# A change to a kernel

A Trainium2 kernel in Tile for eight cores. Each change is traced through the code before it is run; then its result is given, and at the end why.

## The inputs

From the reference program:

~~~python
kernel_name = 'mk_recurrent_d2_jaxref_r8_7eacc9'
~~~

The reference program's inputs, by name, type and shape, before any split over the cores:

~~~text
L0_attn_x: bfloat16 [4, 512, 128]
L0_attn_Wq: bfloat16 [128, 128]
L0_attn_Wk: bfloat16 [128, 128]
L0_attn_Wv: bfloat16 [128, 128]
L0_attn_Wo: bfloat16 [128, 128]
L0_attn_bo: bfloat16 [128]
L0_attn_wk_comp: bfloat16 [16]
L0_attn_wv_comp: bfloat16 [16]
L0_attn_pe: bfloat16 [16, 128]
L0_attn_Wg: bfloat16 [128, 3]
L0_attn_bg: bfloat16 [3]
L0_ffn_W1: bfloat16 [8, 128, 512]
L0_ffn_b1: bfloat16 [8, 512]
L0_ffn_W2: bfloat16 [8, 512, 128]
L0_ffn_b2: bfloat16 [8, 128]
L0_ffn_Wr: bfloat16 [128, 8]
L0_ffn_br: bfloat16 [8]
L1_attn_ln_w: bfloat16 [128]
L1_attn_ln_b: bfloat16 [128]
L1_attn_W_qkv: bfloat16 [128, 384]
L1_attn_b_qkv: bfloat16 [384]
L1_attn_W_proj: bfloat16 [128, 128]
L1_attn_b_proj: bfloat16 [128]
L1_ffn_gate_w: bfloat16 [128, 8]
L1_ffn_gate_b: bfloat16 [8]
L1_ffn_w1: bfloat16 [8, 128, 512]
L1_ffn_b1: bfloat16 [8, 512]
L1_ffn_w2: bfloat16 [8, 512, 128]
L1_ffn_b2: bfloat16 [8, 128]
~~~

## The kernel

This version passes the check below. Parts that the changes do not touch are left out, as marked.

~~~python
import contextlib
import functools
import ml_dtypes
import numpy as np
import concourse.bass as bass
import concourse.tile as tile
from concourse import mybir
from concourse.libnrt import (
    PhysicalAddress,
    get_dma_mask_from_physical,
    logical_to_physical_core_id,
)
F32 = mybir.dt.float32
BF = mybir.dt.bfloat16
U32 = mybir.dt.uint32
AF = mybir.ActivationFunctionType
ALU = mybir.AluOpType
AX = mybir.AxisListType
BIG = 1.0e30
SCALE = float(1.0 / np.sqrt(8.0))
EPS = 1e-5
GROUPS = [list(range(8))]
ACT_SET = 6
def input_shard_spec():
    return {"L0_attn_x": (("core_a", "core_b"), None, None)}
def _bf(a):
    return np.ascontiguousarray(a.astype(ml_dtypes.bfloat16))
@functools.cache
def _tables():
    inv = 1.0 / 10000.0 ** (np.arange(4, dtype=np.float32) * 2.0 / 8)
# ... lines 31 to 33 left out
    for half in range(2):
        pos = np.concatenate([(1 - half) * 256 + np.arange(256), half * 256 + np.arange(256)])
        ang = pos[:, None].astype(np.float32) * inv[None, :]
        C, S = np.cos(ang), np.sin(ang)
        cs.append(np.concatenate([C.T[f_of_d], S.T[f_of_d]], axis=1))
        r = np.arange(32)[:, None]
        mk = np.zeros((32, 8, 96), np.float32)
        kk = np.arange(64)[None, :]
        n = np.arange(32)[None, :]
        for j in range(8):
            ok = (kk <= r + 32) & (kk > r)
# ... lines 45 to 49 left out
        mask.append(np.tile(mk.reshape(32, 768), (4, 1)))
        stab.append(half * 256 + 32 * np.arange(8)[None, :] + (d % 32)[:, None])
    ang = np.arange(512)[:, None].astype(np.float32) * inv[None, :]
    trig = np.concatenate([np.cos(ang), np.sin(ang)], axis=1).reshape(4, 128, 8).transpose(1, 0, 2)
    ident = np.eye(128, dtype=np.float32)
# ... lines 55 to 58 left out
    A = np.zeros((128, 4, 112), np.float32)
    for i in range(4):
        for j in range(4):
            A[32 * i + 3 * j + 0, j, 0:64] = 1
            A[32 * i + 3 * j + 1, j, 64:96] = 1
            A[32 * i + 3 * j + 2, j, 96:112] = 1
    c4 = np.arange(4)[None, :]
    hm = (((d % 32) // 8)[:, None] == c4).astype(np.float32)
    em = ((d % 32)[:, None] == (8 * c4 + 8) % 32).astype(np.float32)
    fm = (f_of_d[:, None] == c4).astype(np.float32)
    ind = ((d // 16)[:, None] == np.arange(8)[None, :]).astype(np.float32)
    ind16 = (d[:, None] == (d % 16)[None, :]).astype(np.float32)
    com_a = np.concatenate([ident, ind16, hm, fm, ind, trig.reshape(128, 32)], axis=1)
    com_b = np.concatenate([rep, A.reshape(128, 448)], axis=1)
    cneg = np.tile((-1e-30 * (np.arange(8) + 1))[None, :], (128, 1))
    iota8 = np.tile(np.arange(8)[None, :], (128, 1))
    kk16 = np.tile((np.arange(16) % 8)[None, :], (128, 1))
    com_f32 = np.concatenate([cneg, iota8, kk16, hm, em, ident[:, 0:8]], axis=1)
    half_f32 = np.stack([np.concatenate([com_f32, t], axis=1) for t in stab]).astype(np.float32)
    return _bf(np.stack(cs)), _bf(np.stack(mask)), half_f32, _bf(com_a), _bf(com_b)
def _ranks(arm):
    base = arm.logical - arm.logical % 8
    phys = [logical_to_physical_core_id(base + q, arm.node_id_4, trn_type="TRN2") for q in range(8)]
    return arm.logical % 8, phys
def _target(arm, rank):
    me, phys = _ranks(arm)
    pa = PhysicalAddress.from_phys(phys[rank], node_id=arm.node_id_4)
    return dict(
        pid=pa.pnc,
        routing_id=pa.rid,
        dma_engine_mask=get_dma_mask_from_physical(int(arm) % 128, phys[rank]),
    )
def kernel(tc, ins, outs):
    nc = tc.nc
    out = outs[0]
    v, sc, g, te = nc.vector, nc.scalar, nc.gpsimd, nc.tensor
    cs_np, mask_np, half_f32_np, com_a_np, com_b_np = _tables()
    t_cs = nc.inline_tensor(cs_np, name="t_cs")
    t_mask = nc.inline_tensor(mask_np, name="t_mask")
    t_half_f32 = nc.inline_tensor(half_f32_np, name="t_half_f32")
    t_com_a = nc.inline_tensor(com_a_np, name="t_com_a")
    t_com_b = nc.inline_tensor(com_b_np, name="t_com_b")
    pid = nc.partition_id()
    half = pid % 2
    sb_cm = tc.sbuf_pool(name="sb", bufs=1)
    with sb_cm as sb:
        cnt = [0]
        pools = {}
        def T(shape, dt=BF, name=None):
            cnt[0] += 1
            return sb.tile(list(shape), dt, name=f"{name or 't'}_{cnt[0]}")
        def psum(tag):
            def alloc(shape, dt=F32):
                cnt[0] += 1
                return pools[tag].tile(list(shape), dt, name=f"{tag}_{cnt[0]}", tag=tag)
            return alloc
        PS, PF, ACC = psum("ps"), psum("pf"), psum("acc")
        EP, RP, OX, FB = psum("ep"), psum("rp"), psum("ox"), psum("ff")
        def mm(o, l, r, start, stop, chk=False):
            return te.matmul(o, l, r, start=start, stop=stop, skip_group_check=not chk)
        x_in = ins["L0_attn_x"]
        xr = T([128, 4, 128], BF, "x")
        nc.sync.dma_start(out=xr[:], in_=x_in[0, :, :].rearrange("(t p) d -> p t d", p=128))
        com = T([128, 304], BF, "com")
        sc.dma_start(out=com[:], in_=t_com_a[:, :])
        sc.add_instruction(
            mybir.InstLoadActFuncSet(
                name=nc.get_next_instruction_name(), act_func_set_id=ACT_SET, ins=[], outs=[]
            )
        )
        ident = com[:, 0:128]
        ind16 = com[:, 128:256]
        hm = com[:, 256:260]
        fm = com[:, 260:264]
        ind = com[:, 264:272]
        trig = com[:, 272:304].rearrange("p (t f) -> p t f", t=4)
        W3 = T([128, 384], BF, "W3")
        nc.sync.dma_start(out=W3[:, 128:256], in_=ins["L0_attn_Wk"][:, :])
        nc.sync.dma_start(out=W3[:, 0:128], in_=ins["L0_attn_Wq"][:, :])
        cst = T([128, 1024], BF, "cst")
        nc.sync.dma_start(out=cst[:], in_=t_cs[bass.ds(half, 1), :, :].squeeze(0))
        Ct, St = cst[:, 0:512], cst[:, 512:1024]
        hf = T([128, 56], F32, "hf")
        nc.sync.dma_start(out=hf[:], in_=t_half_f32[bass.ds(half, 1), :, :].squeeze(0))
        cneg, iota8, kk16 = hf[:, 0:8], hf[:, 8:16], hf[:, 16:32]
        hm32, em32, id8, spos = hf[:, 32:36], hf[:, 36:40], hf[:, 40:48], hf[:, 48:56]
        sc.dma_start(out=W3[:, 256:384], in_=ins["L0_attn_Wv"][:, :])
        W1s, W2s = [], []
        for L in range(2):
            W1s.append(T([128, 8, 512], BF, f"w1_{L}"))
            W2s.append(T([128, 8, 4, 128], BF, f"w2_{L}"))
        def load_w(L, n1, n2):
            for hh in range(2):
                es = slice(4 * hh, 4 * hh + 4)
                nc.sync.dma_start(out=W1s[L][:, es, :], in_=ins[n1][es, :, :].rearrange("e p h -> p e h"))
            for hh in range(2):
                es = slice(4 * hh, 4 * hh + 4)
                nc.sync.dma_start(
                    out=W2s[L][:, es, :, :], in_=ins[n2][es, :, :].rearrange("e (p c) d -> p e c d", c=4)
                )
        wkv = T([128, 2], BF, "wkv")
        v.memset(wkv[:], 0.0)
        pe = T([128, 128], BF, "pe")
        v.memset(pe[:], 0.0)
        rowb = T([128, 400], BF, "rowb")
        v.memset(rowb[:], 0.0)
        b1t = T([128, 8, 4], BF, "b1t")
        b1p = T([128, 512], BF, "b1p")
        v.memset(b1p[:], 0.0)
        g.dma_start(out=wkv[0:16, 0:1], in_=ins["L0_attn_wk_comp"][:].unsqueeze(1))
        g.dma_start(out=wkv[0:16, 1:2], in_=ins["L0_attn_wv_comp"][:].unsqueeze(1))
        Wgr = T([128, 11], BF, "Wgr")
        g.dma_start(out=Wgr[:, 0:3], in_=ins["L0_attn_Wg"][:, :])
        g.dma_start(out=Wgr[:, 3:11], in_=ins["L0_ffn_Wr"][:, :])
        g.dma_start(out=rowb[0:1, 0:3], in_=ins["L0_attn_bg"][:].unsqueeze(0))
        g.dma_start(out=rowb[0:1, 3:11], in_=ins["L0_ffn_br"][:].unsqueeze(0))
        g.dma_start(out=pe[0:16, :], in_=ins["L0_attn_pe"][:, :])
        g.dma_start(out=b1p[0:8, :], in_=ins["L0_ffn_b1"][:, :])
        comb = T([128, 576], BF, "comb")
        nc.sync.dma_start(out=comb[:], in_=t_com_b[:, :])
        rep = comb[:, 0:128]
        Aseg = comb[:, 128:576].rearrange("p (j k) -> p j k", j=4)
        msk2 = T([128, 8, 112], BF, "msk2")
        nc.sync.dma_start(
            out=msk2[:, :, 0:96],
            in_=t_mask[bass.ds(half, 1), :, :].squeeze(0).rearrange("p (j k) -> p j k", j=8),
        )
        load_w(0, "L0_ffn_W1", "L0_ffn_W2")
        nc.sync.dma_start(out=b1t[:], in_=ins["L0_ffn_b1"].rearrange("e (p c) -> p e c", c=4))
        b2pad = T([128, 128], BF, "b2pad")
        g.memset(b2pad[:], 0.0)
        g.dma_start(out=b2pad[0:8, :], in_=ins["L0_ffn_b2"][:, :])
        g.dma_start(out=rowb[0:1, 16:144], in_=ins["L0_attn_bo"][:].unsqueeze(0))
        Wo = T([128, 128], BF, "Wo")
        nc.sync.dma_start(out=Wo[:], in_=ins["L0_attn_Wo"][:, :])
        xo = T([128, 2, 128], BF, "xo")
        nc.sync.dma_start(
            out=xo[:],
            in_=x_in[0, bass.ds(half * 256, 256), :].rearrange("(t p) d -> p t d", p=128),
        )
        Wqkv = T([128, 384], BF, "Wqkv")
        nc.sync.dma_start(out=Wqkv[:], in_=ins["L1_attn_W_qkv"][:, :])
        load_w(1, "L1_ffn_w1", "L1_ffn_w2")
        Wp = T([128, 128], BF, "Wp")
        nc.sync.dma_start(out=Wp[:], in_=ins["L1_attn_W_proj"][:, :])
        lnwb = T([128, 2], BF, "lnwb")
        bqk = T([128, 2], BF, "bqk")
        bv = T([1, 128], BF, "bv")
        gw = T([128, 8], BF, "gw")
        gb = T([128, 8], BF, "gb")
        b1o = T([128, 512], BF, "b1o")
        b2o = T([128, 128], BF, "b2o")
        onerow = ident[:, 0:1].to_broadcast([128, 128])
        rwp = T([128, 2, 128], BF, "rwp")
        v.memset(rwp[:], 0.0)
        xcs = T([128, 128], BF, "xcs")
        v.memset(xcs[:], 0.0)
        wvp = T([128, 128], BF, "wvp")
        v.memset(wvp[:], 0.0)
        Vw = T([64, 8, 16, 9], BF, "Vw")
        v.memset(Vw[:, :, :, 8:9], 1.0)
        Vcs = T([128, 16, 18], BF, "Vcs")
        v.memset(Vcs[:], 0.0)
        v.memset(Vcs[64:96, :, 8:9], 1.0)
        v.memset(Vcs[96:128, :, 17:18], 1.0)
        negm0 = [T([128, 4, 32], BF, "negm0") for _ in range(2)]
        for t in range(2):
            v.memset(negm0[t][:], 0.0)
        V1 = T([128, 4, 16, 9], BF, "V1")
        negm1 = T([128, 2, 4, 4, 32], BF, "negm1")
        wpad = T([128, 2, 128], BF, "wpad")
        every = [T([128, 7, 128], BF, "every") for _ in range(2)]
        for t in range(2):
            v.memset(every[t][:], 0.0)
        zoth = T([128, 256], BF, "zoth")
        cc_cm = tc.collective(
            replica_groups=GROUPS, shared_outs=[zoth[:], every[0][:], every[1][:]], sems=3
        )
        cc = cc_cm.__enter__()
        def rsqrt(var, rows, scale=1.0, bias=EPS, sgn=-0.5, name="rs"):
            l = T([128, rows], F32, name + "l")
            bt = T([128, 1], F32, name + "b")
            v.memset(bt[:], bias)
            sc.activation(l[:], var, AF.Ln, scale=scale, bias=bt[:])
            r = T([128, rows], F32, name)
            sc.activation(r[:], l[:], AF.Exp, scale=sgn)
            return r, l
        W3s = T([128, 256], BF, "W3s")
        w3p = W3[:, 0:256].rearrange("p (a two) -> p a two", two=2)
        w3sp = W3s[:].rearrange("p (a two) -> p a two", two=2)
        w1a, w2a = W1s[0], W2s[0]
        w1v = w1a[:].rearrange("p e (q c) -> p e q c", c=4)
        Wl = T([128, 384], BF, "Wl")
        bcol = T([128, 2], F32, "bcol")
        bqm = T([128, 4], F32, "bqm")
        x1 = T([128, 2, 128], F32, "x1")
        xnT = T([128, 512], BF, "xnT")
        def l0():
            mv = T([128, 4, 2], F32, "mv")
            xn = T([128, 4, 128], BF, "xn")
            for t in range(4):
                st6 = T([128, 6], F32, "st6")
                v.bn_stats(st6[:], xr[:, t, :])
                v.bn_aggr(mv[:, t, :], st6[:])
            rstd, _ = rsqrt(mv[:, :, 1], 4, name="rstd0")
            v.tensor_scalar(w3sp[:, :, 0], w3p[:, :, 1], -1.0, None, ALU.mult)
            v.tensor_copy(w3sp[:, :, 1], w3p[:, :, 0])
            wcx = PS([128, 2])
            mm(wcx[:], ind16, wkv[:], True, True)
            wblk = T([128, 2, 8], F32, "wblk")
            v.tensor_tensor(
                wblk[:],
                ind.unsqueeze(1).to_broadcast([128, 2, 8]),
                wcx[:].unsqueeze(2).to_broadcast([128, 2, 8]),
                ALU.mult,
            )
            for t in range(4):
                v.tensor_scalar(
                    xn[:, t, :], xr[:, t, :], mv[:, t, 0:1], rstd[:, t : t + 1], ALU.subtract, ALU.mult
                )
            RT = T([128, 4, 72], BF, "RT")
            v.tensor_tensor(
                RT[:, :, 0:64].rearrange("p t (f b) -> p t f b", f=8),
# ... lines 282 to 297 left out
            G = T([128, 8, 4, 8], BF, "G")
# ... lines 299 to 337 left out
            kcs = T([128, 48], BF, "kcs")
            v.tensor_scalar(kcs[:, 0:32], ckf[:], pecs[:], None, ALU.add)
            qsb = T([128, 1], BF, "qsb")
            v.tensor_copy(qsb[:], qsum[:])
# ... lines 342 to 347 left out
            im8 = T([128, 8], F32, "im8")
            v.max(im8[:], imps[:])
            ix8 = T([128, 8], U32, "ix8")
            v.max_index(ix8[:], im8[:], imps[:])
# ... lines 352 to 354 left out
            qT = T([128, 256], BF, "qT")
            v.tensor_tensor(qT[:], q12[:, 0, :], q12[:, 1, :], ALU.add)
            qk_s = T([128, 2, 512], BF, "k12")
            pos = T([128, 2, 8], F32, "pos")
            v.scalar_tensor_tensor(
# ... lines 360 to 363 left out
                ALU.mult,
                ALU.add,
            )
            v.tensor_tensor(qk_s[:, 0, :], kps[:, 0, :], Ct, ALU.mult)
            v.tensor_tensor(qk_s[:, 1, :], kps[:, 1, :], St, ALU.mult)
            kT = T([128, 512], BF, "kT")
            v.tensor_tensor(kT[:], qk_s[:, 0, :], qk_s[:, 1, :], ALU.add)
            kall = T([128, 8, 112], BF, "kall")
            hT = T([128, 8, 4, 256], BF, "hT0")
# ... lines 373 to 378 left out
            for i in range(2):
                idx = g.value_load(ix8[0:1, i : i + 1], min_val=0, max_val=31)
                cols.append((idx * 16 + (1 - half) * 256) % 512)
            g.tensor_scalar(qbd[:, :, 3, :], qv, hm32[:, 3:4], None, ALU.mult)
            for i in range(2):
                g.tensor_copy(
# ... lines 385 to 403 left out
            g.memset(wpad[:], 0.0)
            def ups(*chunks, on="A", pool=None):
                for ch in chunks:
                    e, c2 = divmod(ch, 2)
# ... lines 408 to 421 left out
                    for k in range(2):
# ... lines 423 to 425 left out
                        else:
                            v.tensor_scalar(ho[:, k, :], hp[:, k, :], bias, 0.0, ALU.add, ALU.max)
            sc.activation(kall[:, :, 64:96], kcs[:, 0:32].unsqueeze(1).to_broadcast([128, 8, 32]), AF.Copy)
            ups(0, 1)
            for c in range(1, 3):
                sc.activation(qbd[:, :, c, :], qv, AF.Copy, scale=hm32[:, c : c + 1])
            v.tensor_tensor(
                msk2[:, :, 96:112],
# ... lines 434 to 438 left out
            v.tensor_copy(kall[:, :, 32:64], kT[:, 256:512].rearrange("p (j k) -> p j k", j=8))
            v.tensor_scalar(qbd[:, :, 0, :], qv, hm32[:, 0:1], None, ALU.mult)
            def down(t, eh, pool):
                yp = pool([128, 4, 128])
# ... lines 443 to 459 left out
            def vproj0(hh):
                vp = ACC([64, 4, 128])
                for k in range(4):
                    j = 4 * hh + k
                    mm(vp[:, k, :], xnT[:, 224 + 32 * j : 288 + 32 * j], W3[:, 256:384], True, True)
                sc.activation(
                    Vw[:, 4 * hh : 4 * hh + 4, :, 0:8],
                    vp[:].rearrange("p j (h d) -> p j h d", h=16),
                    AF.Copy,
                )
# ... lines 470 to 486 left out
            def rmax(t, i):
                v.tensor_reduce(
                    R4[t][:, i, :, :],
                    rps[t][i][:].rearrange("p j (s k) -> p j s k", k=16),
                    AX.X,
                    ALU.max,
                )
            def mneg(t):
                R = R4[t]
                M3 = T([128, 4, 4, 3], F32, "M3")
                v.tensor_reduce(M3[:, :, :, 0:1], R[:, :, :, 0:4], AX.X, ALU.max)
                v.tensor_reduce(M3[:, :, :, 1:2], R[:, :, :, 4:6], AX.X, ALU.max)
                v.tensor_copy(M3[:, :, :, 2:3], R[:, :, :, 6:7])
                v.tensor_scalar(
# ... lines 501 to 503 left out
                    -1.0,
                    ALU.max,
                    ALU.mult,
                )
            def ntr(t):
                nTp = ACC([128, 128], BF)
                te.transpose(nTp[:], negm0[t][:].rearrange("p i r -> p (i r)"), ident)
                return nTp
            def ncopy(nTp):
                nT = T([128, 128], BF, "nT")
                v.tensor_copy(nT[:], nTp[:])
                return nT
# ... lines 516 to 532 left out
            def l0_exp(t, tps):
                PT = T([112, 4, 4, 4, 32], BF, "PT")
                for i in range(4):
                    sc.activation(
                        PT[:, i, :, :, :].rearrange("p c j q -> p j c q"),
                        tps[i][:].rearrange("p j (c q) -> p j c q", c=4),
                        AF.Exp,
                        scale=SCALE,
                    )
                return PT
# ... lines 543 to 572 left out
            def l0_norm(t, ow, ocs):
                den = T([128, 3, 16], F32, "den")
                ocv = ocs[:].rearrange("p h (s k) -> p s h k", s=2)
                v.tensor_scalar(den[:, 0:2, :], ocv[:, :, :, 8], 1e-30, None, ALU.max)
                v.tensor_scalar(den[:, 2, :], ow[:, :, 8], 1e-30, None, ALU.max)
                v.reciprocal(den[:], den[:])
                v.tensor_tensor(
# ... lines 580 to 592 left out
            def l0_add(o3):
                o01 = T([128, 128], BF, "o01")
                fl = o3[:].rearrange("p s h d -> p s (h d)")
                v.tensor_tensor(o01[:], fl[:, 0], fl[:, 1], ALU.add)
                v.tensor_tensor(o01[:], o01[:], fl[:, 2], ALU.add)
                return o01
            def l0_proj(t, o01):
                oTp = PS([128, 128], BF)
                te.transpose(oTp[:], o01[:], ident)
                v.tensor_copy(oT[:, 128 * t : 128 * t + 128], oTp[:])
                s0 = PS([128, 128])
                mm(s0[:], onerow, rowb[:, 16:144], True, False)
                mm(s0[:], oT[:, 128 * t : 128 * t + 128], Wo[:], False, True)
                return s0
            ups(2, pool=ACC)
            sr = T([128, 2, 8], F32, "sr")
            v.tensor_tensor(sr[:], lgs[:, :, 3:11], cneg.unsqueeze(1).to_broadcast([128, 2, 8]), ALU.max)
            glg = T([128, 2, 3], F32, "glg")
            v.tensor_copy(glg[:], lgs[:, :, 0:3])
            m8 = T([128, 2, 8], F32, "m8")
            for t in range(2):
                v.max(m8[:, t, :], sr[:, t, :])
            gmx = T([128, 2], F32, "gmx")
            v.reduce_max(gmx[:], glg[:], axis=AX.X)
# ... lines 617 to 624 left out
            rex = T([128, 2, 8], F32, "rex")
            sc.activation(rex[:], rd[:], AF.Exp)
            gex = T([128, 2, 3], F32, "gex")
            sc.activation(gex[:], glg[:], AF.Exp)
            vcp = ACC([128, 128])
            mm(vcp[:], xcs[:], W3[:, 256:384], True, False)
# ... lines 631 to 634 left out
            vproj0(1)
            ups(3, 4, 5)
            mneg(0)
            v.tensor_tensor(rex[:], rex[:], rmask[:], ALU.mult)
# ... lines 639 to 644 left out
            for i in range(1, 4):
                rmax(1, i)
            ups(6, 7, 8, 9, 10)
            mneg(1)
            rsum = T([128, 2], F32, "rsum")
# ... lines 650 to 657 left out
            down(0, 0, ACC)
            ups(11)
            tps0 = l0_sc(0, nT0)
            nTp1 = ntr(1)
# ... lines 662 to 667 left out
            v.tensor_copy(rwT[:], rwTp[:])
            ups(14, 15, on="D")
            ups(12, 13)
            tps1 = l0_sc(1, nT1)
            PT1 = l0_exp(1, tps1)
# ... lines 673 to 683 left out
            g.tensor_copy(lnw32[:], lnwb[:, 0:1])
            g.tensor_scalar(Wl[:], Wqkv[:], lnw32[:], None, ALU.mult)
            y0 = ACC([128, 2, 128])
            for t in range(2):
                mm(y0[:, t, :], rwT[:, 128 * t : 128 * t + 128], b2pad[:], t == 0, False)
            for e4 in range(2):
                for t in range(2):
                    for e in range(4 * e4, 4 * e4 + 4):
                        mm(y0[:, t, :], ident, ys0[:, t, e, :], False, e == 7)
            e1 = T([128, 2, 128], F32, "g0e")
            yc = T([128, 2, 128], F32, "g0y")
            v.tensor_scalar(yc[:], y0[:], -40.0, None, ALU.max)
            sc.activation(e1[:], yc[:], AF.Exp, scale=-1.0)
            sc.activation(e1[:], e1[:], AF.Ln, bias=1.0)
            sc.activation(e1[:], e1[:], AF.Exp, scale=-1.0)
            s0_1 = l0_proj(1, o01_1)
            bcp = PF([128, 2])
# ... lines 701 to 703 left out
            mm(bvp[:], lnwb[:, 1:2], Wqkv[:, 256:384], True, True)
            v.tensor_tensor(bcol[:], bcp[:], bqk[:], ALU.add)
            v.tensor_scalar(bqm[:], hm32, bcol[:, 0:1], None, ALU.mult)
            v.tensor_tensor(rowb[0:1, 272:400], bvp[:], bv[:], ALU.add)
            g0 = T([128, 2, 128], F32, "g0g")
            v.tensor_tensor(g0[:], e1[:], y0[:], ALU.mult)
            for t, s0 in ((0, s0_0), (1, s0_1)):
                tmp = T([128, 128], F32, "tmp")
                v.tensor_tensor(tmp[:], g0[:, t, :], s0[:], ALU.mult)
                v.tensor_tensor(x1[:, t, :], tmp[:], xo[:, t, :], ALU.add)
        def l1():
            mv1 = T([128, 2, 2], F32, "mv1")
            for t in range(2):
                st6 = T([128, 6], F32, "st6b")
                v.bn_stats(st6[:], x1[:, t, :])
                v.bn_aggr(mv1[:, t, :], st6[:])
            rs, lrs = rsqrt(mv1[:, :, 1], 2, scale=1.0 + EPS, bias=EPS * EPS, name="rs1")
            rstd1, _ = rsqrt(mv1[:, :, 1], 2, name="rstd1")
            irs = T([128, 2], F32, "irs")
            sc.activation(irs[:], lrs[:], AF.Exp, scale=0.5)
            ir2 = T([128, 2], F32, "ir2")
            v.tensor_tensor(ir2[:], irs[:], rstd1[:], ALU.mult)
            zn = T([128, 2, 128], BF, "zn")
            z = T([128, 2, 128], F32, "z")
            for t in range(2):
                v.tensor_scalar(zn[:, t, :], x1[:, t, :], mv1[:, t, 0:1], rs[:, t : t + 1], ALU.subtract, ALU.mult)
            zTp = RP([128, 256], BF)
            for t in range(2):
# ... lines 732 to 734 left out
            for t in range(2):
                g.tensor_scalar(z[:, t, :], x1[:, t, :], mv1[:, t, 0:1], rstd1[:, t : t + 1], ALU.subtract, ALU.mult)
            for arm in tc.SwitchCoreId([mybir.EngineType.Pool], n=256):
                me, _ = _ranks(arm)
                cc.remote_dma(zoth[:], zT[:], remote_sem=cc.sems[0], **_target(arm, me ^ 1))
                cc.wait_inc(cc.sems[0], 16, acquire=[zoth[:]])
            lp = RP([128, 2, 8])
            for t in range(2):
                mm(lp[:, t, :], zT[:, 128 * t : 128 * t + 128], gw[:], True, True)
            qp1 = FB([128, 256])
            mm(qp1[:], Wl[:, 0:128], zT[:], True, True)
            qb1 = T([128, 4, 256], BF, "qb1")
            def qmask(c):
                sc.activation(
                    qb1[:, c, :], qp1[:], AF.Identity, bias=bqm[:, c : c + 1], scale=hm32[:, c : c + 1]
                )
            k1 = T([128, 512], BF, "k1")
            k1x = T([128, 4, 512], BF, "k1x")
            def kproj(src, o):
                kp_ = (RP if o else EP)([128, 256])
                mm(kp_[:], Wl[:, 128:256], src, True, True)
                sc.activation(k1[:, 256 * o : 256 * o + 256], kp_[:], AF.Identity, bias=bcol[:, 1:2])
                ks = slice(256 * o, 256 * o + 256)
                for c in range(4):
                    g.tensor_scalar(
                        k1x[:, c, ks], k1[:, ks], hm32[:, c : c + 1], em32[:, c : c + 1], ALU.mult, ALU.add
                    )
            def vproj(src, o):
                vp_ = EP([128, 2, 128])
                for t in range(2):
                    mm(vp_[:, t, :], src[:, 128 * t : 128 * t + 128], Wl[:, 256:384], True, False)
                    mm(vp_[:, t, :], onerow, rowb[:, 272:400], False, True)
                return vp_
            def vproj_ev(vp_, o):
                sc.activation(
                    V1[:, 2 * o : 2 * o + 2, :, 0:8], vp_[:].rearrange("p t (h d) -> p t h d", h=16), AF.Copy
                )
            lg = T([128, 2, 8], F32, "lg")
            for t in range(2):
                v.scalar_tensor_tensor(lg[:, t, :], lp[:, t, :], ir2[:, t : t + 1], gb[:], ALU.mult, ALU.add)
            n8 = T([128, 2, 8], F32, "n8")
            i8 = T([128, 2, 8], U32, "i8")
            for t in range(2):
                v.max(n8[:, t, :], lg[:, t, :])
                v.max_index(i8[:, t, :], n8[:, t, :], lg[:, t, :])
            ld = T([128, 2, 8], F32, "ld")
            v.tensor_tensor(ld[:], lg[:], n8[:, :, 0:1].to_broadcast([128, 2, 8]), ALU.subtract)
            qmask(0)
            kproj(zT[:], 0)
            lex = T([128, 2, 8], F32, "lex")
            sc.activation(lex[:], ld[:], AF.Exp)
            d2 = T([128, 2], F32, "d2")
            v.tensor_tensor(d2[:], n8[:, :, 1], n8[:, :, 0], ALU.subtract)
            p2 = T([128, 2], F32, "p2")
            sc.activation(p2[:], d2[:], AF.Exp)
            lsum = T([128, 2], F32, "lsum")
            v.reduce_sum(lsum[:], lex[:], axis=AX.X)
            v.reciprocal(lsum[:], lsum[:])
            i2f = T([128, 2, 2], F32, "i2f")
            v.tensor_copy(i2f[:], i8[:, :, 0:2])
            dif = T([128, 2], F32, "dif")
            v.scalar_tensor_tensor(dif[:], p2[:], 0.0, i2f[:, :, 1], ALU.is_gt, ALU.mult)
            v.tensor_tensor(dif[:], dif[:], i2f[:, :, 0], ALU.max)
            v.tensor_tensor(lsum[:], lsum[:], ir2[:], ALU.mult)
            oh = wpad[:, :, 32:40]
            v.tensor_tensor(
                oh,
                iota8.unsqueeze(1).to_broadcast([128, 2, 8]),
                dif[:].unsqueeze(2).to_broadcast([128, 2, 8]),
                ALU.is_equal,
            )
            v.tensor_tensor(lex[:], lex[:], lsum[:].unsqueeze(2).to_broadcast([128, 2, 8]), ALU.mult)
            v.tensor_tensor(wpad[:, :, 0:8], lex[:], oh, ALU.mult)
            vproj_ev(vproj(zT[:], 0), 0)
            ox = OX([128, 512])
            for _ in range(4):
                mm(ox[:], ident, xnT[:], True, True)
            qmask(1)
            qmask(2)
            kproj(zoth[:], 1)
            vp1 = vproj(zoth[:], 1)
            wTp = RP([128, 256], BF)
            for t in range(2):
                te.transpose(wTp[:, 128 * t : 128 * t + 128], wpad[:, t, :], ident)
            wT = T([128, 256], BF, "wT")
            sc.activation(wT[:], wTp[:], AF.Copy)
            vproj_ev(vp1, 1)
            qmask(3)
            trq = ox[:, 288:416]
            os_ = [ox[:, 144 * t : 144 * t + 144].rearrange("p (h k) -> p h k", h=16) for t in range(2)]
            res = [T([128, 128], BF, "res") for _ in range(2)]
            w1, w2 = W1s[1], W2s[1]
            w1v1 = w1[:].rearrange("p e (q c) -> p e q c", c=4)
            b1ov = b1o[:].rearrange("p (q c) -> p q c", c=4)
            hT1 = T([128, 4, 256], BF, "hT1")
            ys = T([128, 2, 8, 128], BF, "ys")
            us = [(t, c) for t in range(2) for c in range(4)]
            rps, qxs, PTs1, hps, ysr = {}, {}, {}, {}, {}
            def R(u, i):
                t, c = us[u]
                P = slice(32 * i, 32 * i + 32)
                rps[u, i] = RP([128, 512])[:]
                mm(rps[u, i], qb1[P, c, 128 * t : 128 * t + 128], k1[P, :], True, True)
            def r(u, i):
                t, c = us[u]
                row = (8 * c + 8) % 32
                with nc.allow_low_precision(reason="softmax shift"):
                    v.tensor_reduce(negm1[:, t, c, i, row : row + 1], rps[u, i], AX.X, ALU.max, negate=True)
            def TR(u):
                t, c = us[u]
                mm(trq, negm1[:, t, c].rearrange("p i r -> p (i r)"), ident, True, True)
            def QX(u):
                t, c = us[u]
                qx = T([128, 128], BF, "qx")
                v.tensor_tensor(qx[:], trq, qb1[:, c, 128 * t : 128 * t + 128], ALU.add)
                qxs[u] = qx
            def E(u, k):
                t, c = us[u]
                if k == 0:
                    PTs1[u] = T([128, 4, 4, 128], BF, "PT1")
                PT, qx = PTs1[u], qxs[u]
                for i in (2 * k, 2 * k + 1):
                    tp = EP([128, 512])
                    P = slice(32 * i, 32 * i + 32)
                    for kt in range(4):
                        ks = slice(128 * kt, 128 * kt + 128)
                        mm(tp[:, ks], k1x[P, c, ks], qx[P, :], kt == 0, kt == 3)
                    sc.activation(
                        PT[:, i, :, :], tp[:].rearrange("p (a q) -> p a q", a=4), AF.Exp, scale=SCALE
                    )
            def V(u, i0=0, i1=4):
                t, c = us[u]
                for i in range(i0, i1):
                    h = 4 * i + c
                    for kt in range(4):
                        mm(os_[t][:, h, :], PTs1[u][:, i, kt, :], V1[:, kt, h, :], kt == 0, kt == 3)
            def up(n):
                c2, k, part = n // 4, (n // 2) % 2, n % 2
                c = 2 * c2 + k
                if n % 4 == 0:
                    hps[0] = FB([128, 2, 256])
                hp = hps[0]
                for e in range(4 * part, 4 * part + 4):
                    mm(hp[:, k, :], w1v1[:, e, :, c], xe1[:, e, :], e == 0 and k == 0, False)
                if part:
                    mm(hp[:, k, :], b1ov[:, :, c], wT[:], False, True)
                if n % 4 == 3:
                    sc.activation(hT1[:, 2 * c2 : 2 * c2 + 2, :], hp[:], AF.Relu)
            def down(n):
                t, e, part = (n // 2) % 2, 4 * (n // 4), n % 2
                if part == 0:
                    ysr[0] = FB([128, 4, 128])
                yp = ysr[0]
                for c in range(2 * part, 2 * part + 2):
                    mm(yp[:], hT1[:, c, 128 * t : 128 * t + 128], w2[:, e : e + 4, c, :], c == 0, c == 3)
                if part:
                    yr = T([128, 4, 128], BF, "ysr")
                    sc.activation(yr[:], yp[:], AF.Copy)
                    g.tensor_tensor(
                        ys[:, t, e : e + 4, :],
                        yr[:],
                        oh[:, t, e : e + 4].unsqueeze(2).to_broadcast([128, 4, 128]),
                        ALU.mult,
                    )
            def ysum(y1, part):
                if part == 0:
                    for t in range(2):
                        mm(y1[:, t, :], wT[:, 128 * t : 128 * t + 128], b2o[:], t == 0, False)
                for t in range(2):
                    for e in range(4 * part, 4 * part + 4):
                        mm(y1[:, t, :], ident, ys[:, t, e, :], False, e == 7)
            def out_norm(t):
                o = os_[t]
                rc = T([128, 16], F32, "rc")
                v.reciprocal(rc[:], o[:, :, 8])
                on = T([128, 128], BF, "on")
                v.tensor_tensor(
                    on[:].rearrange("p (h d) -> p h d", h=16),
                    o[:, :, 0:8],
                    rc[:].unsqueeze(2).to_broadcast([128, 16, 8]),
                    ALU.mult,
                )
                return on
            def out_proj(t, on):
                sp = RP([128, 128])
                mm(sp[:], onerow, rowb[:, 144:272], True, False)
                oTp = RP([128, 128], BF)
                te.transpose(oTp[:], on[:], ident)
                oT1 = T([128, 128], BF, "oT1")
                v.tensor_copy(oT1[:], oTp[:])
                mm(sp[:], oT1[:], Wp[:], False, True)
                return sp
            def send(t):
                for arm in tc.SwitchCoreId([mybir.EngineType.Pool], n=256):
                    me, phys = _ranks(arm)
                    if me != 0:
                        cc.remote_dma(
                            every[t][:, me - 1, :], res[t][:], remote_sem=cc.sems[1 + t], **_target(arm, 0)
                        )
                    else:
                        n_in = sum(
                            get_dma_mask_from_physical(phys[q], phys[0]).bit_count() for q in range(1, 8)
                        )
                        cc.wait_inc(cc.sems[1 + t], n_in, acquire=[every[t][:]])
            xe1 = T([128, 8, 256], BF, "xe1")
            wb = T([128, 8, 256], BF, "wb")
            def bcast(e0, n, bp_):
                for k in range(n):
                    e = e0 + k
                    mm(bp_[:, k, :], ident[:, e : e + 1].to_broadcast([128, 128]), wT[:], True, True)
                sc.activation(wb[:, e0 : e0 + n, :], bp_, AF.Copy)
            def xmul(e, n, eng):
                eng.tensor_tensor(
                    xe1[:, e : e + n, :],
                    wb[:, e : e + n, :],
                    zT[:].unsqueeze(1).to_broadcast([128, n, 256]),
                    ALU.mult,
                )
            R(0, 0)
            R(0, 1)
            R(0, 2)
            r(0, 0)
            r(0, 1)
            bcast(0, 2, EP([128, 2, 256])[:])
            bcast(2, 2, EP([128, 2, 256])[:])
            R(0, 3)
            r(0, 2)
            r(0, 3)
            bcast(4, 2, EP([128, 2, 256])[:])
            bcast(6, 2, FB([128, 2, 256])[:])
            R(1, 0)
            mm(ox[:], ident, xnT[:], True, True)
            xmul(0, 2, v)
            xmul(2, 2, g)
            e1 = T([128, 2, 128], F32, "g1e")
            yc = T([128, 2, 128], F32, "g1y")
            g1 = T([128, 2, 128], F32, "g1g")
            zb = T([128, 128], F32, "g1z")
            ups = [functools.partial(up, n) for n in range(8)]
            dns = [functools.partial(down, n) for n in range(8)]
            F = {2: ups[3:6], 3: ups[6:8], 4: dns[0:2], 5: dns[2:5], 6: dns[5:8]}
            TR(0)
            R(1, 1)
            QX(0)
            xmul(4, 2, v)
            xmul(6, 2, g)
            R(1, 2)
            E(0, 0)
            ups[0]()
            r(1, 0)
            r(1, 1)
            R(1, 3)
            E(0, 1)
            ups[1]()
            r(1, 2)
            R(2, 0)
            R(2, 1)
            r(1, 3)
            ups[2]()
            for u in range(2, 8):
                fs = list(F.get(u, ()))
                if u == 7:
                    y1 = FB([128, 2, 128])
                    fs = [functools.partial(ysum, y1, k) for k in range(2)]
                TR(u - 1)
                r(u, 0)
                QX(u - 1)
                fs[0]()
                R(u, 2)
                R(u, 3)
                E(u - 1, 0)
                r(u, 1)
                r(u, 2)
                V(u - 2)
                fs[1]()
                if u < 7:
                    R(u + 1, 0)
                    R(u + 1, 1)
                r(u, 3)
                E(u - 1, 1)
                if len(fs) > 2:
                    fs[2]()
            TR(7)
            v.tensor_scalar(yc[:], y1[:], -40.0, None, ALU.max)
            sc.activation(e1[:], yc[:], AF.Exp, scale=-1.0)
            QX(7)
            on0 = out_norm(0)
            E(7, 0)
            V(6)
            E(7, 1)
            sp0 = out_proj(0, on0)
            w0 = T([128, 128], F32, "w0")
            v.tensor_tensor(w0[:], z[:, 0, :], sp0[:], ALU.add)
            sc.activation(e1[:], e1[:], AF.Ln, bias=1.0)
            sc.activation(e1[:], e1[:], AF.Exp, scale=-1.0)
            V(7)
            on1 = out_norm(1)
            v.tensor_tensor(g1[:], e1[:], y1[:], ALU.mult)
            g.tensor_tensor(w0[:], w0[:], g1[:, 0, :], ALU.mult)
            g.tensor_tensor(res[0][:], w0[:], x1[:, 0, :], ALU.add)
            send(0)
            sp1 = out_proj(1, on1)
            v.tensor_tensor(zb[:], g1[:, 1, :], z[:, 1, :], ALU.mult)
            v.tensor_tensor(zb[:], zb[:], x1[:, 1, :], ALU.add)
            s1 = T([128, 128], F32, "s1")
            v.tensor_tensor(s1[:], sp1[:], g1[:, 1, :], ALU.mult)
            v.tensor_tensor(res[1][:], s1[:], zb[:], ALU.add)
            send(1)
            return res
        E3 = {mybir.EngineType.PE, mybir.EngineType.Activation, mybir.EngineType.DVE}
        def scoped(spec, body, engines):
            with contextlib.ExitStack() as st:
                for tag, bufs in spec:
                    pools[tag] = st.enter_context(tc.psum_pool(name=tag, bufs=bufs))
                with tc.manual_schedule(engines=engines):
                    return body()
        scoped((("ps", 4), ("pf", 2), ("acc", 2)), l0, E3 | {mybir.EngineType.Pool})
        res = scoped((("ep", 3), ("rp", 3), ("ox", 1), ("ff", 1)), l1, E3)
        cc_cm.__exit__(None, None, None)
        of = out[:, :, :].rearrange("b s d -> (b s) d")
        rest = of[256:2048, :].rearrange("(r t p) d -> p r t d", p=128, t=2)
        for t in range(2):
            sc.dma_start(out=of[128 * t : 128 * t + 128, :], in_=res[t][:])
            nc.sync.dma_start(out=rest[:, :, t, :], in_=every[t][:])
~~~

## The check

Each version is built for the chip and then run in the instruction-level simulator with its race detector on. The run must end, and the outputs must be finite and agree with the reference within bounds. A version can fail by a data race, a semaphore race, a deadlock, NaN or inf, wrong values, a read of memory that it has not written, or a refusal by the build. The simulator fills memory that was never written with NaN and refuses most reads of bytes that still belong to an earlier tile. Tile gives a tile its slot at its first write; tiles of one tag take their slots in the order in which the code first writes them, while other ready work may be reordered; a deadlock over slots is found when the kernel is built.

## Change 1, to the kernel above

~~~diff
--- before.py
+++ after.py
@@ -132,6 +132,8 @@
         fm = com[:, 260:264]
         ind = com[:, 264:272]
         trig = com[:, 272:304].rearrange("p (t f) -> p t f", t=4)
+        zz = T([128, 1792], BF, "zz")
+        v.memset(zz[:], 0.0)
         W3 = T([128, 384], BF, "W3")
         nc.sync.dma_start(out=W3[:, 128:256], in_=ins["L0_attn_Wk"][:, :])
         nc.sync.dma_start(out=W3[:, 0:128], in_=ins["L0_attn_Wq"][:, :])
@@ -227,12 +229,11 @@
         V1 = T([128, 4, 16, 9], BF, "V1")
         negm1 = T([128, 2, 4, 4, 32], BF, "negm1")
         wpad = T([128, 2, 128], BF, "wpad")
-        every = [T([128, 7, 128], BF, "every") for _ in range(2)]
-        for t in range(2):
-            v.memset(every[t][:], 0.0)
+        every = nc.dram_tensor("gathered", [1792, 128], BF)
+        nc.sync.dma_start(out=every[:, :].rearrange("(p a) d -> p (a d)", p=128), in_=zz[:])
         zoth = T([128, 256], BF, "zoth")
         cc_cm = tc.collective(
-            replica_groups=GROUPS, shared_outs=[zoth[:], every[0][:], every[1][:]], sems=3
+            replica_groups=GROUPS, shared_outs=[zoth[:], every[:, :]], sems=2
         )
         cc = cc_cm.__enter__()
         def rsqrt(var, rows, scale=1.0, bias=EPS, sgn=-0.5, name="rs"):
@@ -822,7 +823,7 @@
             qmask(3)
             trq = ox[:, 288:416]
             os_ = [ox[:, 144 * t : 144 * t + 144].rearrange("p (h k) -> p h k", h=16) for t in range(2)]
-            res = [T([128, 128], BF, "res") for _ in range(2)]
+            res = T([128, 2, 128], BF, "res")
             w1, w2 = W1s[1], W2s[1]
             w1v1 = w1[:].rearrange("p e (q c) -> p e q c", c=4)
             b1ov = b1o[:].rearrange("p (q c) -> p q c", c=4)
@@ -924,18 +925,17 @@
                 v.tensor_copy(oT1[:], oTp[:])
                 mm(sp[:], oT1[:], Wp[:], False, True)
                 return sp
-            def send(t):
+            def send():
                 for arm in tc.SwitchCoreId([mybir.EngineType.Pool], n=256):
                     me, phys = _ranks(arm)
                     if me != 0:
-                        cc.remote_dma(
-                            every[t][:, me - 1, :], res[t][:], remote_sem=cc.sems[1 + t], **_target(arm, 0)
-                        )
+                        dst = every[256 * (me - 1) : 256 * me, :].rearrange("(t p) d -> p t d", p=128)
+                        cc.remote_dma(dst, res[:], remote_sem=cc.sems[1], **_target(arm, 0))
                     else:
                         n_in = sum(
                             get_dma_mask_from_physical(phys[q], phys[0]).bit_count() for q in range(1, 8)
                         )
-                        cc.wait_inc(cc.sems[1 + t], n_in, acquire=[every[t][:]])
+                        cc.wait_inc(cc.sems[1], n_in, acquire=[every[:, :]])
             xe1 = T([128, 8, 256], BF, "xe1")
             wb = T([128, 8, 256], BF, "wb")
             def bcast(e0, n, bp_):
@@ -969,10 +969,9 @@
             e1 = T([128, 2, 128], F32, "g1e")
             yc = T([128, 2, 128], F32, "g1y")
             g1 = T([128, 2, 128], F32, "g1g")
-            zb = T([128, 128], F32, "g1z")
             ups = [functools.partial(up, n) for n in range(8)]
             dns = [functools.partial(down, n) for n in range(8)]
-            F = {2: ups[3:6], 3: ups[6:8], 4: dns[0:2], 5: dns[2:5], 6: dns[5:8]}
+            F = {2: ups[3:6], 3: ups[6:8], 4: dns[0:2], 5: dns[2:4], 6: dns[4:6], 7: dns[6:8]}
             TR(0)
             R(1, 1)
             QX(0)
@@ -985,17 +984,14 @@
             r(1, 1)
             R(1, 3)
             E(0, 1)
+            R(2, 0)
             ups[1]()
             r(1, 2)
-            R(2, 0)
             R(2, 1)
             r(1, 3)
             ups[2]()
             for u in range(2, 8):
                 fs = list(F.get(u, ()))
-                if u == 7:
-                    y1 = FB([128, 2, 128])
-                    fs = [functools.partial(ysum, y1, k) for k in range(2)]
                 TR(u - 1)
                 r(u, 0)
                 QX(u - 1)
@@ -1015,31 +1011,32 @@
                 if len(fs) > 2:
                     fs[2]()
             TR(7)
-            v.tensor_scalar(yc[:], y1[:], -40.0, None, ALU.max)
-            sc.activation(e1[:], yc[:], AF.Exp, scale=-1.0)
             QX(7)
             on0 = out_norm(0)
+            y1 = FB([128, 2, 128])
+            ysum(y1, 0)
             E(7, 0)
             V(6)
             E(7, 1)
             sp0 = out_proj(0, on0)
             w0 = T([128, 128], F32, "w0")
             v.tensor_tensor(w0[:], z[:, 0, :], sp0[:], ALU.add)
+            ysum(y1, 1)
+            v.tensor_scalar(yc[:], y1[:], -40.0, None, ALU.max)
+            sc.activation(e1[:], yc[:], AF.Exp, scale=-1.0)
             sc.activation(e1[:], e1[:], AF.Ln, bias=1.0)
             sc.activation(e1[:], e1[:], AF.Exp, scale=-1.0)
             V(7)
             on1 = out_norm(1)
+            sp1 = out_proj(1, on1)
             v.tensor_tensor(g1[:], e1[:], y1[:], ALU.mult)
             g.tensor_tensor(w0[:], w0[:], g1[:, 0, :], ALU.mult)
-            g.tensor_tensor(res[0][:], w0[:], x1[:, 0, :], ALU.add)
-            send(0)
-            sp1 = out_proj(1, on1)
-            v.tensor_tensor(zb[:], g1[:, 1, :], z[:, 1, :], ALU.mult)
-            v.tensor_tensor(zb[:], zb[:], x1[:, 1, :], ALU.add)
+            g.tensor_tensor(res[:, 0, :], w0[:], x1[:, 0, :], ALU.add)
             s1 = T([128, 128], F32, "s1")
-            v.tensor_tensor(s1[:], sp1[:], g1[:, 1, :], ALU.mult)
-            v.tensor_tensor(res[1][:], s1[:], zb[:], ALU.add)
-            send(1)
+            v.tensor_tensor(s1[:], z[:, 1, :], sp1[:], ALU.add)
+            v.tensor_tensor(s1[:], s1[:], g1[:, 1, :], ALU.mult)
+            v.tensor_tensor(res[:, 1, :], s1[:], x1[:, 1, :], ALU.add)
+            send()
             return res
         E3 = {mybir.EngineType.PE, mybir.EngineType.Activation, mybir.EngineType.DVE}
         def scoped(spec, body, engines):
@@ -1052,7 +1049,5 @@
         res = scoped((("ep", 3), ("rp", 3), ("ox", 1), ("ff", 1)), l1, E3)
         cc_cm.__exit__(None, None, None)
         of = out[:, :, :].rearrange("b s d -> (b s) d")
-        rest = of[256:2048, :].rearrange("(r t p) d -> p r t d", p=128, t=2)
-        for t in range(2):
-            sc.dma_start(out=of[128 * t : 128 * t + 128, :], in_=res[t][:])
-            nc.sync.dma_start(out=rest[:, :, t, :], in_=every[t][:])
+        nc.sync.dma_start(out=of[256:2048, :], in_=every[:, :])
+        sc.dma_start(out=of[0:256, :].rearrange("(t p) d -> p t d", p=128), in_=res[:])
~~~

### Trace

**Step 1. The hunks in order.**
- `zz`, [128, 1792] BF, is new in SBUF, with a VectorE memset.
- `every` turns from two SBUF tiles [128, 7, 128] into one DRAM tensor "gathered" [1792, 128], zero-filled from `zz` on the sync queue. `shared_outs` becomes two entries, `sems` 3 becomes 2.
- `res` turns from two tiles into one [128, 2, 128].
- `send(t)` becomes `send()`: one remote DMA on `cc.sems[1]`, one wait.
- `zb` goes. `F` spreads `dns` over u = 4..7, two each.
- `R(2, 0)` moves ahead of `ups[1]()` and `r(1, 2)` (tag rp).
- `y1 = FB(...)` and both `ysum` calls leave u = 7 for the tail (tag ff).
- The tail arithmetic is reordered: `yc`, `e1`, `sp1`, `s1`, `res`.
- The last DMAs become one from `every` and one from `res`.

**Step 2. Space and the zero fill.** `zz` takes 1792·2 = 3584 bytes per partition. The removed tiles took 2·7·128·2 = 3584. `zb` saves 512, and `res` is 512 either way. SBUF does not grow. In `every[:, :].rearrange("(p a) d -> p (a d)", p=128)`, a = 1792/128 = 14 and 14·128 = 1792, matching `zz[:]`. Rows of one partition are contiguous in DRAM, so a and d merge. `zz` is fully written by `v.memset(zz[:], 0.0)` before the DMA, and as an SBUF tile its read is ordered behind the memset. The fill is needed: a core with `me != 0` gets nothing from peers yet copies all of `every` to `out`.

**Step 3. Indices of the gather.** For me = 1, `dst` is rows 0..255; for me = 4, rows 768..1023; for me = 7, rows 1536..1791. The last bound equals 1792. `rearrange("(t p) d -> p t d", p=128)` gives [128, 2, 128], the shape of `res[:]`. Row 256(me−1)+128t+p holds token 128t+p of that core. `of[256:2048, :]` is 1792 rows and puts the same row at 256·me+128t+p. The old `rest` view, "(r t p) d" with r = me−1, addressed the same place. Core 0's rows go through `of[0:256, :].rearrange("(t p) d -> p t d", p=128)`. The placements agree, and the seven destinations are disjoint.

**Step 4. Semaphores.** Indices used are `cc.sems[0]` for `zoth` and `cc.sems[1]` for the gather; `sems=2` covers both. Formerly each of sems 1 and 2 received seven remote DMAs and was waited on for `n_in`. Now sem 1 receives seven, each with the mask from `_target(arm, 0)`, and `n_in` still sums bit counts for q = 1..7. Does the new shape change the count? The middle dimension of 2 adds descriptors, not senders. The expected count stays one mask per sender. No other increment goes to sem 1, so no other group can satisfy that wait.

**Step 5. Can the zero fill overwrite a peer's rows, or the output DMA read too early?** The fill is traced before `cc_cm.__enter__()`, and `every[:, :]` is among `shared_outs`, the list by which peers learn that the buffer may be written. The read is traced after `cc.wait_inc(cc.sems[1], n_in, acquire=[every[:, :]])`, which names the same range. The Trainium skill says a later DMA needs the earlier one's completion semaphore, even on one queue, so both edges must really be emitted. The printed declarations ask for both. Whether a plain DRAM tensor gets the same tracking as a tile is not visible, so some doubt remains, but no printed line lacks its declaration. A remote write to HBM by DMA is legal in memory terms.

**Step 6. Does `R(2, 0)` block on rp?** Three slots. `R(1, 0)`, `R(1, 1)` and `R(1, 2)` are live; `R(1, 3)` needs `r(1, 0)`, and `R(2, 0)` needs `r(1, 1)`. On VectorE both `r(1, 0)` and `r(1, 1)` are written before `R(1, 3)`. Their inputs are earlier PE work. `R(2, 1)` then needs `r(1, 2)`, written just before it and reading `R(1, 2)`. No wait points forward. The loop keeps its old pattern from there.

**Step 7. The ff slot.** One bank. u = 4 runs down 0, 1; u = 5 runs 2, 3; u = 6 runs 4, 5; u = 7 runs 6, 7. Each pair opens one `FB` tile at part 0, and part 1 ends with `sc.activation(yr[:], yp[:], AF.Copy)`. `fs[1]()` exists for every u: lengths are 3, 2, 2, 2, 2, 2. `y1` is first written by `ysum(y1, 0)` after the loop, behind the ACT copy of `down(7)`. That copy is written before `E(6, 1)`, and its only matmuls precede. `ysum` part 0 reads `ys` experts 0..3 from down 0..3, and part 1 reads 4..7 from down 4..7. All eight Pool products are traced earlier.

**Step 8. Is the accumulation in `y1` intact when split?** The first matmul has start for t = 0 only. It clears the bank, so t = 1's first matmul overwrites its clear columns. Between the parts come `E(7, 0)`, `V(6)`, `E(7, 1)` and `out_proj(0, on0)`, which write ep, ox and rp banks. None clears the ff bank. The reads `yc` and `g1` follow part 1.

**Step 9. The tail across three queues.** PE: `ysum` 0, E and V, `sp0`, its transpose, the projection (needs VectorE `oT1`), `ysum` 1, `V(7)`, `sp1`. VectorE: `on0`, the `oT1` copy, `w0`, `yc` (needs `ysum` 1), `on1` (needs `V(7)`), the second `oT1` copy, `g1`, `s1`. ACT: both E(7) pairs, then the three `e1` activations. For rp, after `R(7, 3)` come `sp0`, `oTp`, `sp1`, `oTp`; the second `oTp` can take the place of `sp0`, whose reader `w0` is written earlier. No cycle forms.

**Step 10. Operands and values.** `res[:, 1, :] = (z + sp1)·g1 + x1` for t = 1. The old form was `sp1·g1 + (g1·z + x1)`, the same value up to rounding, and it mirrors t = 0. VectorE takes one PSUM input in each of `s1` and `g1`. Pool touches `w0`, `g1`, `x1` and `res`, all SBUF. `res` halves are written by Pool and VectorE before `send()` and the final DMA.

**Step 11. Weighing.** Parts of `down`, `ups` and `l0` helpers are left out, but the l1 versions are printed. Nothing traced fails. The riskiest new access is DRAM `every`, filled, remotely written and read back; `shared_outs=[zoth[:], every[:, :]]` and `acquire=[every[:, :]]` close it. The remaining risk is a race there if those declarations do not hold for DRAM. A pass is forecast.

Verdict before the run: it passes the check (chance of passing: 70 in 100).

### Result

The version passed the check.

## Why change 1 passed

A near version produced NaN or inf:

~~~text
concourse.bass_interp.WorkerFailure: Worker process crashed during simulation: 2 (exit code 1), 3 (exit code 1), 4 (exit code 1), 5 (exit code 1), 6 (exit code 1), 7 (exit code 1), 8 (exit code 1)
Worker 2 raised bass_rust.NonfiniteError: gathered has 229376 nan elements, 100%
(The other workers' errors are in this exception's `raised`, and on stderr.)
~~~

From that version to this one:

~~~diff
--- before.py
+++ after.py
@@ -133,4 +133,6 @@
         ind = com[:, 264:272]
         trig = com[:, 272:304].rearrange("p (t f) -> p t f", t=4)
+        zz = T([128, 1792], BF, "zz")
+        v.memset(zz[:], 0.0)
         W3 = T([128, 384], BF, "W3")
         nc.sync.dma_start(out=W3[:, 128:256], in_=ins["L0_attn_Wk"][:, :])
@@ -229,4 +231,5 @@
         wpad = T([128, 2, 128], BF, "wpad")
         every = nc.dram_tensor("gathered", [1792, 128], BF)
+        nc.sync.dma_start(out=every[:, :].rearrange("(p a) d -> p (a d)", p=128), in_=zz[:])
         zoth = T([128, 256], BF, "zoth")
         cc_cm = tc.collective(
~~~

The riskiest point is the new DRAM tensor `every`. In `send()`, only the `me == 0` core receives rows; a core with `me != 0` just pushes `res[:]` to core 0. Yet every core runs `nc.sync.dma_start(out=of[256:2048, :], in_=every[:, :])`. On seven cores, the zero fill is therefore the only writer of that source.

The near version shows this. Without `v.memset(zz[:], 0.0)` and `nc.sync.dma_start(out=every[:, :].rearrange("(p a) d -> p (a d)", p=128), in_=zz[:])`, workers 2 to 8 crashed; the one error printed, worker 2's, is `gathered has 229376 nan elements, 100%`. That number is 1792·128, the whole tensor. Worker 1 is not listed; it is likely core 0, whose 7·256 = 1792 rows all arrive from peers. The rule comes from the check: memory never written holds NaN.

On core 0, the fill must precede the peers' writes, and the copy must follow them. The fill stands before `cc_cm.__enter__()` with `every[:, :]` in `shared_outs`. `cc.wait_inc(cc.sems[1], n_in, acquire=[every[:, :]])` holds no engine; it makes this core's later reads of `every` wait for the count, and the copy after the join waits for the largest total over the arms.

The trace in hindsight. The forecast was right. Step 2 decided it: it named the cores with `me != 0` that receive nothing and copy all of `every`, and the fill that serves them.

Step 7 is false in "All eight Pool products are traced earlier". `down` issues `g.tensor_tensor` only under `if part:`, so the eight calls give four products, at n = 1, 3, 5 and 7. All four are traced before `ysum`, so the conclusion holds.

Step 5 left open whether a plain DRAM tensor is tracked like a tile; the pass shows that the race detector found no unordered accesses to `every` in this run, and is no proof for the chip. No step that decided the outcome rested on left-out lines.

To carry over. When a gather buffer moves to a DRAM tensor that every core copies out but only one core receives into, check that each other core writes the whole tensor itself first, and that on the receiving core this fill is declared before the peers' writes and the copy acquires the buffer after them.
